# A change to a kernel

A Trainium2 kernel in raw Bass. Each change is traced through the code before it is run; then its result is given, and at the end why.

## The inputs

From the reference program:

~~~python
kernel_name = 'mk_gnn_preln_d1_gnn_r64_739004'
_drawn_inputs = setup_inputs
def setup_inputs(seed: int=0):
    np.random.seed(seed)
    _w = jnp.asarray
    def _rec_inputs():
        import jax
        import jax.numpy as jnp
        _gk = jax.random.key(seed)
        x = -0.000202 + 1 * jax.random.normal(jax.random.fold_in(_gk, 1), (100000, 128), jnp.float32)
        _s = jax.random.randint(jax.random.fold_in(_gk, 2), (25000,), 0, 100000, jnp.int32)
        _d = jax.random.randint(jax.random.fold_in(_gk, 3), (25000,), 0, 100000, jnp.int32)
        _loop = jnp.arange(100000, dtype=jnp.int32)
        src = jnp.concatenate([_s, _d, _loop])
        dst = jnp.concatenate([_d, _s, _loop])
        _o = jnp.argsort(dst, stable=True)
        src = src[_o]
        dst = dst[_o]
        return (x, src, dst)
    x, src, dst = _rec_inputs()
    def _L0_gnn_setup():
        import jax, jax.numpy as jnp
        import numpy as np
        N_NODES = 50000
        N_EDGES = 12500
        D_IN, D_HID, D_OUT = (128, 256, 128)
        key = jax.random.key(seed)
        ks = jax.random.split(key, 12)
        s = lambda k, fi, fo: jax.random.normal(k, (fi, fo), jnp.float32) * (1.0 / np.sqrt(fi))
        return {'features': jax.random.normal(ks[0], (N_NODES, D_IN), jnp.float32), 'ws0': s(ks[1], D_IN, D_HID), 'wn0': s(ks[2], D_IN, D_HID), 'b0': jnp.zeros((D_HID,), jnp.float32), 'ws1': s(ks[3], D_HID, D_HID), 'wn1': s(ks[4], D_HID, D_HID), 'b1': jnp.zeros((D_HID,), jnp.float32), 'ws2': s(ks[5], D_HID, D_OUT), 'wn2': s(ks[6], D_HID, D_OUT), 'b2': jnp.zeros((D_OUT,), jnp.float32), 'src': jax.random.randint(ks[7], (N_EDGES,), 0, N_NODES, jnp.int32), 'dst': jax.random.randint(ks[8], (N_EDGES,), 0, N_NODES, jnp.int32)}
    _L0_gnn_all = _L0_gnn_setup()
    _L0_gnn_in = {k: v for k, v in _L0_gnn_all.items() if k in ('ws0', 'wn0', 'b0', 'ws1', 'wn1', 'b1', 'ws2', 'wn2', 'b2')}
    del _L0_gnn_all
    return {'x': x, 'src': src, 'dst': dst, 'L0_gnn_ws0': _L0_gnn_in['ws0'], 'L0_gnn_wn0': _L0_gnn_in['wn0'], 'L0_gnn_b0': _L0_gnn_in['b0'], 'L0_gnn_ws1': _L0_gnn_in['ws1'], 'L0_gnn_wn1': _L0_gnn_in['wn1'], 'L0_gnn_b1': _L0_gnn_in['b1'], 'L0_gnn_ws2': _L0_gnn_in['ws2'], 'L0_gnn_wn2': _L0_gnn_in['wn2'], 'L0_gnn_b2': _L0_gnn_in['b2']}
def setup_inputs(seed=0):
    import zlib
    import numpy as np
    out = dict(_drawn_inputs(seed))
    spreads = {'L0_gnn_b0': (0.0, 0.1), 'L0_gnn_b1': (0.0, 0.1), 'L0_gnn_b2': (0.0, 0.1)}
    factors = {}
    for name, (base, spread) in spreads.items():
        noise = np.random.default_rng([zlib.crc32(name.encode()), seed]).standard_normal(out[name].shape)
        drawn = base * np.exp(spread * noise) if base else spread * noise
        out[name] = jnp.asarray(drawn.astype(out[name].dtype))
    for name, factor in factors.items():
        out[name] = (out[name] * factor).astype(out[name].dtype)
    return out
~~~

## The kernel

This version passes the check below. Parts that the changes do not touch are left out, as marked.

~~~python
import concourse.bass as bass
from concourse import mybir
from contextlib import ExitStack
FP32 = mybir.dt.float32
FP32R = mybir.dt.float32r
I32 = mybir.dt.int32
ALU = mybir.AluOpType
ACT = mybir.ActivationFunctionType
AX = mybir.AxisListType
P = 128
N_NODES = 100000
N_EDGES = 150000
D = 128
H = 256
PAIR = 2 * P
SLOTS = 4
# ... lines 17 to 24 stand in the diff
N_ROWS = NODE_TILES * P
N_PAD = 3 * TRIPLES * P
GROUP = 4 * P
GROUPS = N_ROWS // GROUP
ROW = 60
ROWS = N_EDGES // ROW
WIN = 300
SHARED_FROM = SHARED * TRIPLES
SHARED_CHUNK = SHARED_FROM // TP
SHARED_CHUNKS = CHUNKS - SHARED_CHUNK
EP = 125
# ... lines 36 to 46 stand in the diff
        self.n = use * slots + slot if not looped or slot else use * slots
        self.half = slot % 2
    def back(self, lag):
        at = self.slot - lag
        rounds = at // self.slots
# ... lines 52 to 56 left out
def peeled(step, first, last, total, slots=SLOTS):
    for n in range(first, last):
        step(Step(n // slots, n % slots, total, False, slots))
def looped(eng, step, first_use, last_use, total, slots=SLOTS):
    with eng.Fori(first_use, last_use) as i:
        for slot in range(slots):
            step(Step(i, slot, total, True, slots))
def pipeline(eng, step, total, lag, rounds=2, slots=SLOTS):
    assert lag < rounds * slots and total % slots == 0
    peeled(step, 0, rounds * slots, total, slots)
    looped(eng, step, rounds, total // slots, total, slots)
    peeled(step, total, total + lag, total, slots)
def build(nc, x, src, dst, dst_starts, windows, ws0, wn0, b0, ws1, wn1, b1, ws2, wn2, b2, out):
    p_dram = nc.dram_tensor("p_rows", [N_ROWS, H], FP32).ap()
    q_dram = nc.dram_tensor("q_rows", [N_ROWS, H], FP32).ap()
    z_dram = nc.dram_tensor("z_rows", [N_ROWS, D], FP32).ap()
    h0_sums = nc.dram_tensor("h0_sums", [N_ROWS, D], FP32).ap()
    p_sums = nc.dram_tensor("p_sums", [N_ROWS, H], FP32).ap()
    z_sums = nc.dram_tensor("z_sums", [N_ROWS, D], FP32).ap()
    y_dram = nc.dram_tensor("y_rows", [N_PAD, D], FP32).ap()
# ... lines 77 to 79 left out
    with ExitStack() as ctx:
        def sb(name, shape, dt=FP32):
            return ctx.enter_context(nc.sbuf_tensor(name, shape, dt))
        def sem(name):
            return ctx.enter_context(nc.semaphore(name))
# ... lines 85 to 90 left out
        ident = sb("ident", [P, P])
# ... lines 92 to 100 left out
        slot_index = sb("slot_index", [P, TILES], I32)
        slot_node = sb("slot_node", [P, TILES])
# ... lines 103 to 105 left out
        fast = sb("fast", [P, 1])
        general_flag = sb("general_flag", [1, 1], I32)
        layer_mem = sb("layer_mem", [P, LAYER_MEM])
        taken = [0]
        def part(a, b):
            at = taken[0]
# ... lines 112 to 117 left out
        WIDE = CHUNKS * WIN
# ... lines 119 to 129 left out
        win_mem = sb("win_mem", [P, CHUNKS * 2 * WIN], I32)
        win = win_mem[0:TP, :].rearrange("p (c e w) -> p c e w", c=CHUNKS, e=2)
        win_dst, win_src = win[:, :, 0, :], win[:, :, 1, :]
        wf_loop, wf_own, wf_next, wf_rank, wf_apart = (wide_part(i) for i in range(1, 6))
        wf_key_mem = sb("wf_key_mem", [P, GE_MEM])
        wf_key = wf_key_mem[0:TP, 0:WIDE].rearrange("p (c w) -> p c w", c=CHUNKS)
        loop_count = sb("loop_count", [TP, 1])
        nodes_in = sb("nodes_in", [TP, CHUNKS])
        nodes_total = sb("nodes_total", [TP, 1])
        keys = sb("keys", [TP, CHUNKS, P])
        keys_t = sb("keys_t", [P, TILES])
        empty_t = sb("empty_t", [P, TILES])
        key_i = sb("key_i", [P, TILES], I32)
        node_i = sb("node_i", [P, TILES], I32)
# ... lines 144 to 152 stand in the diff
        stored_rows = [sb(f"stored_rows{i}", [P, 2 * H]) for i in range(SLOTS)]
# ... lines 154 to 194 left out
        def ge_part(rows, width):
            at = ge_taken[0]
# ... lines 197 to 221 left out
        ps_agg, ps_turn = (ctx.enter_context(nc.psum_tensor(f"ps_{k}", [P, 512], FP32)) for k in ("agg", "turn"))
        ps_hid = [ctx.enter_context(nc.psum_tensor(f"ps_hid{i}", [P, 512], FP32)) for i in range(2)]
        ps_out = [ctx.enter_context(nc.psum_tensor(f"ps_out{i}", [P, 1024], FP32)) for i in range(2)]
        row_sums = [ps_agg[:, :], ps_turn[:, :], ps_hid[0][:, :], ps_hid[1][:, :]]
        l1_turn = [ps_out[0][:, i * 512:(i + 1) * 512] for i in range(2)]
# ... lines 227 to 232 stand in the diff
        dst_loaded, starts_loaded, counted = sem("dst_loaded"), sem("starts_loaded"), sem("counted")
# ... lines 234 to 241 stand in the diff
        padding_stored = sem("padding_stored")
# ... lines 243 to 272 left out
                    self.degree_done = sem("degree_done")
# ... lines 274 to 297 left out
        ge_nodes_set, ge_nodes_off = sem("ge_nodes_set"), sem("ge_nodes_off")
# ... lines 299 to 305 left out
        def all_stored(eng, stored, per_slot):
            for one in stored:
                eng.wait_ge(one, per_slot * 16)
        SLOT_USES = PAIRS // SLOTS
        TRIPLE_USES = TRIPLES // SLOTS
        CHUNK_ORDER = [c for one in zip(range(ACT_CHUNKS, CHUNKS), range(ACT_CHUNKS)) for c in one]
# ... lines 312 to 317 stand in the diff
            sp.dma_start(starts_b, dst_starts.rearrange("(a n) -> a n", a=1).to_broadcast([TP, ROWS])
# ... lines 319 to 328 left out
            sp.dma_start(weights[:, W2:W2 + 2, 0:D], wn2.rearrange("(k p) n -> p k n", p=P)).then_inc(w_loaded, 16)
            sp.dma_start(weights[:, W2:W2 + 2, D:2 * D], ws2.rearrange("(k p) n -> p k n", p=P)).then_inc(w_loaded, 16)
# ... lines 331 to 334 left out
            sp.dma_start(y_dram[N_ROWS:N_PAD, :].rearrange("(j p) f -> p j f", p=P),
                         ones[:, :].rearrange("p (a f) -> p a f", a=1).to_broadcast([P, 3 * TRIPLES - NODE_TILES, D])
                         ).then_inc(padding_stored, 16)
            def general(pass_no):
# ... lines 339 to 344 stand in the diff
                                     zero_rows[:, 0:NODE_TILES]).then_inc(ge_zeroed, 16)
# ... lines 346 to 348 left out
                    with sp.Fori(0, GROUPS) as i:
# ... lines 350 to 353 left out
                        sp.sem_inc(sp_may_load, 1)
                    sp.sem_inc(ge_cleared, 1)
                    if pass_no > 0:
                        rows, added = [None, (q_dram, p_sums), (y_dram, z_sums)][pass_no]
# ... lines 358 to 419 left out
        def _(pool):
# ... lines 421 to 426 left out
            for q in range(2):
                pool.memset(h_nbr[q][:, :, D:D + 2], 1.0).then_inc(nbr_cleared, 1)
            pool.memset(inv_degree[:, NODE_TILES:TILES], 1.0).then_inc(nbr_cleared, 1)
# ... lines 430 to 436 left out
            last_row = pool.snap(limit)
# ... lines 438 to 443 stand in the diff
                pool.wait_ge(ge_cleared, pass_no + 1)
                with_degree = pass_no == 0
                puts = 2 if with_degree else 1
                with pool.Fori(0, EW) as i:
                    pool.wait_ge(ge_index, i + (pass_no * EW + 1))
                    pool.sem_inc(pool_may_go, 1)
# ... lines 450 to 470 left out
                    pool.sem_inc(pool_may_go, 1)
                if pass_no == 0:
                    pool.wait_ge(ge_index_set, 1)
# ... lines 474 to 480 stand in the diff
                            pool.wait_ge(L0.gathered[first.slot], first.use * 32)
                        pool.tensor_copy(gather_at[first.slot][:, 0:2], slot_index[:, bass.ds(first.n * 2, 2)]
                                         ).then_inc(L0.index_copied, 1)
                    s = first.back(1)
                    if s.live():
                        if s.has(SLOTS):
                            pool.wait_ge(L0.normed, s.back(SLOTS).n + 1)
                        pool.wait_ge(L0.index_copied, s.n + 1)
                        pool.sem_inc(pool_may_go, 1)
                        for j in range(2):
                            pool.indirect_dma_start(raw[s.slot][0:rows, 2 + j, :], None, table,
                                                    bass.IndirectOffsetOnAxis(gather_at[s.slot][0:rows, j:j + 1], axis=0),
                                                    bounds_check=last_row, oob_is_err=False
                                                    ).then_inc(L0.gathered[s.slot], 16)
                    t, u = first.back(2), first.back(3)
                    if t.live():
                        pool.wait_ge(L0.moments_ready, t.n + 1)
                        pool.tensor_tensor(minus_mean[t.half][:, :], moments[t.half][:, :, 0], minus_ones[:, :], ALU.mult
                                           ).then_inc(L0.mean_turned, 1)
                        pool.wait_ge(L0.mean_turned, t.n + 1)
                        pool.wait_ge(L0.rstd_ready, t.n + 1)
                        if t.has(2):
                            pool.wait_ge(L0.normed, t.back(2).n + 1)
                        pool.tensor_tensor(shift[t.half][:, :], minus_mean[t.half][:, :], rstd[t.half][:, :], ALU.mult
                                           ).then_inc(L0.shift_ready, 1)
                    if u.live():
                        two = bass.ds(u.n * 2, 2)
# ... lines 508 to 514 stand in the diff
                        pool.wait_ge(freed, s.back(SLOTS).n + 1)
                    pool.wait_ge(layer.index_copied, s.n + 1)
                    pool.sem_inc(pool_may_go, 1)
# ... lines 518 to 523 left out
            def triple_gathers(s):
# ... lines 525 to 527 left out
                pool.sem_inc(pool_may_go, 1)
                for j in range(SHARED):
                    pool.indirect_dma_start(triple_rows_in[s.slot][:, j, :], None, z_dram,
                                            bass.IndirectOffsetOnAxis(gather_at[s.slot][:, j:j + 1], axis=0),
                                            bounds_check=last_row, oob_is_err=False
                                            ).then_inc(L2.gathered[s.slot], 16)
            pool.wait_ge(flag_set, 1)
# ... lines 535 to 543 stand in the diff
            all_stored(pool, L0.stored, 2 * SLOT_USES)
            general(1)
            gathers(L1, p_dram, nbr, L1.summed, H)
# ... lines 547 to 550 left out
        def _(act):
# ... lines 552 to 554 left out
            for c in range(ACT_CHUNKS):
                if c:
                    act.wait_ge(counted, c)
                act.activation(scratch_act, starts_b, ACT.Sign, scale=-1.0, bias=from_first[:, c:c + 1],
                               accum_out=below[:, c:c + 1]).then_inc(counted, 1)
            act.wait_ge(w_loaded, 16 * 7)
            act.activation(w_hi[:, :, :], weights[:, :, :], ACT.Copy).then_inc(w_hi_ready, 1)
            act.wait_ge(win_gathered, 16 * CHUNKS)
            act.wait_ge(counted, ACT_CHUNKS)
# ... lines 564 to 567 left out
            for c in range(CHUNKS):
                act.activation(wf_rank[:, c, :], win_dst[:, c, :], ACT.Identity, bias=tile_base[:, c:c + 1]
# ... lines 570 to 577 stand in the diff
                if not s.live():
                    return
                act.wait_ge(layer.gathered[s.slot], (s.use + 1) * 32)
# ... lines 581 to 584 left out
            def layer0(general):
                def step(first):
# ... lines 587 to 698 left out
        def _(dve):
# ... lines 700 to 713 left out
            def own_step(ins):
                done[0] += 1
                ins.then_inc(prep, 1)
                dve.wait_ge(prep, done[0])
# ... lines 718 to 746 left out
            dve.wait_ge(win_gathered, 16 * CHUNKS)
            dve.wait_ge(counted, ACT_CHUNKS)
# ... lines 749 to 752 left out
            dve.wait_ge(ranked, CHUNKS)
            own_step(dve.scalar_tensor_tensor(wf_own, wf_apart, P / 2, wf_own, op0=ALU.is_lt, op1=ALU.mult))
            own_step(dve.tensor_tensor(wf_loop, wf_own, wf_next, ALU.mult))
            dve.sem_inc(loops_found, 1)
# ... lines 757 to 824 stand in the diff
                    with_degree = pass_no == 0
# ... lines 826 to 875 left out
                    if pass_no > 0:
                        with dve.Fori(0, NODE_TILES) as i:
# ... lines 878 to 881 left out
                            if pass_no == 1:
                                made.then_inc(ge_q_made, 1)
                                dve.tensor_scalar(ge_alone[:, :], ge_base[:, bass.ds(i, 1)], 0.0, None,
                                                  op0=ALU.is_equal).then_inc(ge_q_made, 1)
# ... lines 886 to 890 left out
                    if pass_no == 1:
                        dve.memset(slot_node[:, :], -float(SENTINEL)).then_inc(ge_nodes_off, 1)
# ... lines 893 to 904 stand in the diff
                if s.has(SLOTS):
                    dve.wait_ge(L1.gathered[s.slot], s.use * 32)
                dve.tensor_copy(gather_at[s.slot][:, 0:2], slot_index[:, bass.ds(s.n * 2, 2)]
# ... lines 908 to 917 left out
            def means(layer, s, width, added):
# ... lines 919 to 921 left out
                for j in range(2):
                    last = dve.scalar_tensor_tensor(agg[s.half][:, j, 0:width],
                                                    row_sums[s.slot][:, j * H:j * H + width],
                                                    inv_degree[:, bass.ds(s.n * 2 + j, 1)],
# ... lines 926 to 932 stand in the diff
                    dve.wait_ge(L0.gathered[t.slot], (t.use + 1) * 32)
# ... lines 934 to 964 left out
                if s.live():
                    dve.wait_ge(L0.summed, s.n + 1)
                    if s.has(2):
# ... lines 968 to 973 stand in the diff
                                             rows[:, :, 0:D], op0=ALU.mult, op1=ALU.add).then_inc(L0.own_added, 1)
                    dve.wait_ge(L0.degree_done, s.n + 1)
                    dve.reciprocal(inv_degree[:, two], degree[s.half][:, :]).then_inc(L0.recip_done, 1)
                if t.live():
                    dve.wait_ge(L0.p_ready, t.n + 1)
                    dve.wait_ge(L0.scale_ready, t.n + 1)
                    for j in range(2):
                        last = dve.scalar_tensor_tensor(q_out[t.slot][:, j, :], p_out[t.slot][:, j, :],
# ... lines 982 to 993 left out
                if t.live():
# ... lines 995 to 997 left out
                    dve.tensor_tensor(hid_lo[t.half][:, :, :], h1[t.half][:, :, :],
# ... lines 999 to 1005 stand in the diff
                nbr_lo_part(L1, first.back(4), L1_SPLIT, H)
# ... lines 1007 to 1017 left out
                if t.live():
# ... lines 1019 to 1021 left out
                    for j in range(2):
                        last = dve.scalar_tensor_tensor(y_out[t.slot][:, j, :], z_out[t.slot][:, j, :],
# ... lines 1024 to 1032 left out
            def layer2(first):
# ... lines 1034 to 1039 left out
                if s.live():
# ... lines 1041 to 1047 left out
                    for j in range(3):
                        last = dve.scalar_tensor_tensor(y_plus_sums[s.half][:, j, :],
# ... lines 1050 to 1054 left out
                if t.live():
                    dve.wait_ge(L2.x_added, t.n + 1)
                    dve.wait_ge(L2.y_added, t.n + 1)
                    if t.has(SLOTS):
                        dve.wait_ge(L2.stored[t.slot], t.use * 16)
                    dve.tensor_tensor(triple_out[t.slot], x_plus_b2[t.half], y_plus_sums[t.half],
                                      ALU.add).then_inc(L2.rows_ready, 1)
            dve.tensor_copy(b2_held, b2_rows[:, :]).then_inc(L2.b2_put, 1)
            dve.wait_ge(L2.b2_put, 1)
            pipeline(dve, layer2, TRIPLES, 6, rounds=3)
# ... lines 1065 to 1085 stand in the diff
                    with_degree = pass_no == 0
                    fetches = 3 if with_degree else 2
                    first = pass_no * EW
                    with pe.Fori(0, EW) as i:
                        pe.wait_ge(ge_spread, i + (first + 1))
                        nc.tensor.matmul(ps_hid[1][0:EP, 0:EP], ge_dst_b[:, :], ident[0:EP, 0:EP],
                                         is_transpose=True, start=True, stop=True).then_inc(ge_turned, 1)
# ... lines 1093 to 1100 left out
            pe.wait_ge(flag_set, 1)
            pe.wait_ge(nbr_cleared, SLOTS + 3)
            general(0)
            def product(o, pairs):
                terms = [t for (a_hi, a_lo), (b_hi, b_lo) in pairs
                         for t in ((a_hi, b_hi), (a_hi, b_lo), (a_lo, b_hi))]
# ... lines 1107 to 1113 stand in the diff
                    if t.has(2):
                        pe.wait_ge(L0.h1_made, t.back(2).n + 1)
                    for m in range(2):
                        out_features = slice(m * P, (m + 1) * P)
                        last = product(ps_hid[t.half][:, m * PAIR:(m + 1) * PAIR],
                                       [((w_hi[:, W0 + k, out_features], w_lo[:, W0 + k, out_features]),
                                         (cat_hi[t.half][:, k, :], cat_lo[t.half][:, k, :])) for k in range(2)])
                    last.then_inc(L0.hid_done, 1)
                t = s.back(2)
                if t.live():
                    pe.wait_ge(L0.selected, t.n + 1)
                    pe.wait_ge(L0.normed, t.n + 1)
# ... lines 1126 to 1131 stand in the diff
                    last.then_inc(L0.summed, 1)
                t = s.back(3)
                if t.live():
                    pe.wait_ge(L0.agg_ready, t.n + 1)
                    if t.has(1):
                        pe.wait_ge(L0.lo_ready, t.back(1).n + 1)
                    for j in range(2):
                        for k, rows in enumerate((h_own[t.half], agg[t.half])):
                            at = k * PAIR + j * P
                            last = nc.tensor.matmul(ps_turn[:, at:at + P], rows[:, j, 0:D], ident[:, :],
                                                    is_transpose=True, start=True, stop=True)
                    last.then_inc(L0.turned, 1)
                t = s.back(5)
                if t.live():
                    pe.wait_ge(L0.h1_lo_ready, t.n + 1)
                    if t.has(2):
                        pe.wait_ge(L0.rows_ready, t.back(2).n + 1)
                    for j in range(2):
                        nodes = slice(j * P, (j + 1) * P)
                        last = product(ps_out[t.half][:, j * 2 * H:(j + 1) * 2 * H], [
                            ((hid_hi[t.half][:, m, nodes], hid_lo[t.half][:, m, nodes]),
# ... lines 1153 to 1159 stand in the diff
                    pe.wait_ge(L1.nbr_split, s.n + 1)
                    pe.wait_ge(L1.gathered[s.slot], (s.use + 1) * 32)
# ... lines 1162 to 1187 left out
                if t.live():
# ... lines 1189 to 1191 left out
                    for m in range(2):
                        for j in range(2):
                            at = m * PAIR + j * P
# ... lines 1195 to 1244 left out
~~~

## The check

Each version is built for the chip and then run in the instruction-level simulator with its race detector on. The run must end, and the outputs must be finite and agree with the reference within bounds. A version can fail by a data race, a semaphore race, a deadlock, NaN or inf, wrong values, a read of memory that it has not written, or a refusal by the build. The simulator fills memory that was never written with NaN and refuses most reads of bytes that still belong to an earlier tile.

## Change 1, to the kernel above

~~~diff
--- before.py
+++ after.py
@@ -17,8 +17,8 @@
 PAIRS = -(-N_NODES // (PAIR * SLOTS)) * SLOTS
 NODE_TILES = 2 * PAIRS
 SHARED = 2
-CHUNKS = 7
-ACT_CHUNKS = 4
+CHUNKS = 9
+ACT_CHUNKS = 5
 TRIPLES = -(-NODE_TILES // (3 * SLOTS)) * SLOTS
 TP = -(-3 * TRIPLES // CHUNKS)
 TILES = CHUNKS * TP
@@ -36,11 +36,13 @@
 EW = N_EDGES // EP
 SENTINEL = 1 << 20
 EPS = 1e-5
-ROUNDS = 13
+ROUNDS = 14
 SLOT_ROWS = P
+CHUNK_USES = TP // (2 * SLOTS)
+ROUND_USES = ROUNDS // 2
 L1_SPLIT = 1
-LAYER_MEM = 12600
-GE_MEM = 2400
+LAYER_MEM = 16200
+GE_MEM = 2700
 class Step:
     def __init__(self, use, slot, total, looped, slots):
         self.use, self.slot, self.total, self.looped, self.slots = use, slot, total, looped, slots
@@ -144,9 +146,12 @@
         shared_keys = sb("shared_keys", [TP, SHARED * SHARED_CHUNKS, P])
         triple_index = sb("triple_index", [P, TRIPLES * SHARED], I32)
         triple_node = sb("triple_node", [P, TRIPLES * 2 * SHARED])
-        spare = [layer_mem[:, 4096 + i * SHARED_FROM:4096 + (i + 1) * SHARED_FROM] for i in range(4)]
-        shared_t, shared_empty = spare[0], spare[1]
-        shared_i, merged_i = (t.bitcast(I32) for t in spare[2:4])
+        spare = [win_mem[:, 1712 + i * SHARED_FROM:1712 + (i + 1) * SHARED_FROM] for i in range(4)]
+        shared_t, shared_empty = (t.bitcast(FP32) for t in spare[0:2])
+        shared_i, merged_i = spare[2:4]
+        best_now = [sb(f"best_now{i}", [TP, 8]) for i in range(2)]
+        edge_count = sb("edge_count", [TP, CHUNKS])
+        over = sb("over", [TP, CHUNKS + 2 * SHARED_CHUNKS])
         faults = sb("faults", [P, 8])
         fault_sum = sb("fault_sum", [P, 1])
         loaded_rows = [sb(f"loaded_rows{i}", [P, 2 * H]) for i in range(SLOTS)]
@@ -227,6 +232,7 @@
         l1_out = [ps_out[1][:, i * 512:(i + 1) * 512] for i in range(2)]
         x_plus_b2 = [ps_out[0][:, i * 512:i * 512 + 3 * D].rearrange("p (j f) -> p j f", j=3) for i in range(2)]
         b2_held = ps_out[1][:, 0:D]
+        strips = [ps_agg[:, D + 2 + j * H:D + 2 + j * H + TP] for j in range(2)]
         w_loaded, bias_loaded = sem("w_loaded"), sem("bias_loaded")
         iota_made, const_made = sem("iota_made"), sem("const_made")
         w_hi_ready, w_ready = sem("w_hi_ready"), sem("w_ready")
@@ -234,8 +240,10 @@
         rows_found, win_gathered = sem("rows_found"), sem("win_gathered")
         ranked, loops_found, loops_counted = sem("ranked"), sem("loops_found"), sem("loops_counted")
         shared_made, shared_turned = sem("shared_made"), sem("shared_turned")
+        edges_found, edges_counted = sem("edges_found"), sem("edges_counted")
+        tables_made, keys_put, strips_read, shared_read = (
+            sem("tables_made"), sem("keys_put"), sem("strips_read"), sem("shared_read"))
         prep = sem("prep")
-        keys_copied = sem("keys_copied")
         keys_ready, keys_taken, keys_turned = sem("keys_ready"), sem("keys_taken"), sem("keys_turned")
         faults_ready, faults_summed, flag_set = sem("faults_ready"), sem("faults_summed"), sem("flag_set")
         rows_made, base_turned = sem("rows_made"), sem("base_turned")
@@ -312,6 +320,13 @@
         CHUNK_ORDER += [c for c in range(CHUNKS) if c not in CHUNK_ORDER]
         GENERAL = [(x, h0_sums, D), (p_dram, p_sums, H), (z_dram, z_sums, D)]
         ZERO_ROWS = 4 * P
+        def chunk_uses(c):
+            return c * CHUNK_USES, min((c + 1) * CHUNK_USES, SLOT_USES)
+        def run_uses(eng, step, first, last, peel):
+            split = min(max(first, peel), last)
+            peeled(step, first * SLOTS, split * SLOTS, PAIRS)
+            if split < last:
+                looped(eng, step, split, last, PAIRS)
         block = ctx.enter_context(nc.Block())
         @block.sync
         def _(sp):
@@ -339,6 +354,7 @@
                 table, sums, width = GENERAL[pass_no]
                 with sp.If(sp.value_load(general_flag[0:1, 0:1], min_val=0, max_val=1) != 0):
                     if pass_no == 0:
+                        sp.wait_ge(tables_made, 1)
                         sp.dma_start(src_all[:, :], src_flat).then_inc(ge_loaded, 16)
                         sp.wait_ge(ge_zero_made, 1)
                         sp.dma_start(degree_dram.rearrange("(a p c) o -> a p (c o)", a=1, p=P)[0],
@@ -438,6 +454,7 @@
             def general_sums(pass_no):
                 table, sums, width = GENERAL[pass_no]
                 if pass_no == 0:
+                    pool.wait_ge(tables_made, 1)
                     pool.memset(zero_rows[:, :], 0.0).then_inc(ge_zero_made, 1)
                     pool.iota(slot_index[:, :], pattern=[[P, TILES]], base=0, channel_multiplier=1
                               ).then_inc(ge_index_set, 1)
@@ -474,7 +491,7 @@
             def general(pass_no):
                 with pool.If(pool.value_load(general_flag[0:1, 0:1], min_val=0, max_val=1) != 0):
                     general_sums(pass_no)
-            def layer0_gathers(table, rows):
+            def layer0_gathers(table, rows, by_chunk):
                 def step(first):
                     if first.live():
                         if first.has(SLOTS):
@@ -508,7 +525,13 @@
                         pool.wait_ge(L0.recip_done, u.n + 1)
                         pool.tensor_tensor(self_scale[:, two], inv_degree[:, two], fast[:, :].to_broadcast([P, 2]),
                                            ALU.mult).then_inc(L0.scale_ready, 1)
-                pipeline(pool, step, PAIRS, 3)
+                if not by_chunk:
+                    pipeline(pool, step, PAIRS, 3)
+                    return
+                for c in range(CHUNKS):
+                    pool.wait_ge(tables_made, c + 1)
+                    run_uses(pool, step, *chunk_uses(c), 2)
+                peeled(step, PAIRS, PAIRS + 3, PAIRS)
             def gathers(layer, table, rows_in, freed, width):
                 def gather(s):
                     if s.has(SLOTS):
@@ -535,9 +558,9 @@
             pool.wait_ge(nbr_cleared, SLOTS + 3)
             with pool.If(pool.value_load(general_flag[0:1, 0:1], min_val=0, max_val=1) != 0):
                 general_sums(0)
-                layer0_gathers(h0_sums, P)
+                layer0_gathers(h0_sums, P, False)
             with pool.Else():
-                layer0_gathers(x, SLOT_ROWS)
+                layer0_gathers(x, SLOT_ROWS, True)
             for q in range(SLOTS):
                 pool.memset(nbr[q][:, :, :], 0.0).then_inc(nbr_cleared, 1)
             pool.wait_ge(nbr_cleared, SLOTS + 3 + SLOTS)
@@ -570,8 +593,10 @@
                                ).then_inc(ranked, 1)
             act.wait_ge(loops_found, 1)
             act.activation(wf_next, wf_loop, ACT.Copy, accum_out=loop_count[:, :]).then_inc(loops_counted, 1)
-            act.wait_ge(keys_turned, 1)
-            act.activation(keys_t[:, 4 * TP:TILES], l1_turn[1][:, 0:(CHUNKS - 4) * TP], ACT.Copy).then_inc(keys_copied, 1)
+            act.wait_ge(edges_found, 1)
+            for c in range(CHUNKS):
+                act.activation(wf_apart[:, c, :], wf_own[:, c, :], ACT.Copy, accum_out=edge_count[:, c:c + 1]
+                               ).then_inc(edges_counted, 1)
             def flagged():
                 return act.value_load(general_flag[0:1, 0:1], min_val=0, max_val=1) != 0
             def nbr_hi_part(layer, s, tiles, width):
@@ -757,68 +782,100 @@
             dve.wait_ge(ranked, 2 * CHUNKS)
             dve.scalar_tensor_tensor(wf_key[:, :, :], win_src, float(P), wf_rank, op0=ALU.mult, op1=ALU.add)
             own_step(dve.scalar_tensor_tensor(wf_own, wf_apart, P / 2, wf_loop, op0=ALU.is_lt, op1=ALU.subtract))
+            dve.sem_inc(edges_found, 1)
             own_step(dve.tensor_tensor(wf_key[:, :, :], wf_key[:, :, :], wf_own, ALU.mult))
             dve.memset(keys[:, :, ROUNDS * 8:P], 0.0)
-            for r in range(ROUNDS):
-                best = [keys[:, c, r * 8:(r + 1) * 8] for c in range(CHUNKS)]
-                for c in range(CHUNKS):
-                    if r:
-                        dve.wait_ge(keys_taken, (r - 1) * CHUNKS + c + 1)
-                    dve.max(best[c], wf_key[:, c, :]).then_inc(keys_ready, 1)
-                if r < ROUNDS - 1:
-                    for c in range(CHUNKS):
-                        dve.wait_ge(keys_ready, r * CHUNKS + c + 1)
-                        dve.match_replace(wf_key[:, c, :], best[c], wf_key[:, c, :], 0.0).then_inc(keys_taken, 1)
-            dve.wait_ge(keys_ready, ROUNDS * CHUNKS)
-            for j in range(SHARED):
-                for q in range(SHARED_CHUNKS):
-                    ranks = len(range(j, P, SHARED))
-                    last = dve.tensor_copy(shared_keys[:, j * SHARED_CHUNKS + q, P - ranks:P][:, ::-1],
-                                           keys[:, SHARED_CHUNK + q, j::SHARED])
-            last.then_inc(shared_made, 1)
             dve.tensor_scalar(below[:, :], wf_rank[:, :, WIN - 1], P + 1.0, None, op0=ALU.is_lt)
             dve.wait_ge(loops_counted, 1)
-            dve.tensor_tensor(faults[0:TP, 2:3], nodes_total[:, :], loop_count[:, :], ALU.not_equal)
-            own_step(dve.reduce_max(faults[0:TP, 4:5], keys[:, :, ROUNDS * 8 - 1], AX.X))
+            own_step(dve.tensor_tensor(faults[0:TP, 2:3], nodes_total[:, :], loop_count[:, :], ALU.not_equal))
             dve.reduce_sum(faults[0:TP, 3:4], below[:, :], AX.X)
-            dve.wait_ge(keys_turned, 1)
-            own_step(dve.tensor_copy(keys_t[:, 0:4 * TP], l1_turn[0][:, 0:4 * TP]))
-            dve.wait_ge(keys_copied, 1)
-            own_step(dve.tensor_scalar(key_i[:, :], keys_t[:, :], -1.0, None, op0=ALU.add))
-            dve.tensor_scalar(slot_index[:, :], key_i[:, :], 7, None, op0=ALU.logical_shift_right)
+            for r in range(ROUNDS):
+                best = keys[:, 0, r * 8:(r + 1) * 8]
+                if r:
+                    dve.wait_ge(keys_taken, r)
+                dve.max(best, wf_key[:, 0, :]).then_inc(keys_ready, 1)
+                dve.wait_ge(keys_ready, r + 1)
+                dve.match_replace(wf_key[:, 0, :], best, wf_key[:, 0, :], 0.0).then_inc(keys_taken, 1)
+                if r == 7:
+                    dve.wait_ge(edges_counted, CHUNKS)
+                    dve.tensor_scalar(over[:, 0:CHUNKS], edge_count[:, :], 8.0 * ROUNDS - 0.5, None, op0=ALU.is_gt)
+                    for j in range(SHARED):
+                        at = CHUNKS + j * SHARED_CHUNKS
+                        last = dve.scalar_tensor_tensor(
+                            over[:, at:at + SHARED_CHUNKS], edge_count[:, j * SHARED_CHUNKS:(j + 1) * SHARED_CHUNKS], 2.0,
+                            edge_count[:, SHARED_CHUNK:CHUNKS], op0=ALU.mult, op1=ALU.add)
+                    own_step(last)
+                    own_step(dve.tensor_scalar(over[:, CHUNKS:], over[:, CHUNKS:], 2.0 * P + 0.5, None, op0=ALU.is_gt))
+                    dve.reduce_max(faults[0:TP, 4:5], over[:, :], AX.X).then_inc(faults_ready, 1)
+                if r == 10:
+                    dve.wait_ge(faults_summed, 1)
+                    own_step(dve.reduce_sum(fault_sum[:, :], ps_out[1][:, 0:8], AX.X))
+                    dve.tensor_scalar(fast[:, :], fault_sum[:, :], 0.0, None, op0=ALU.is_equal)
+                    own_step(dve.tensor_scalar(general_flag[:, :], fault_sum[0:1, :], 0.0, None, op0=ALU.is_gt))
+                    dve.sem_inc(flag_set, 1)
+            def read_strips(c):
+                dve.wait_ge(keys_turned, c + 1)
+                own_step(dve.tensor_copy(keys_t[:, c * TP:(c + 1) * TP], strips[0]))
+                if c >= SHARED_CHUNK:
+                    shared_column_turned(c, 0).then_inc(strips_read, 1)
+            def read_last_strip(c):
+                dve.wait_ge(shared_turned, c - SHARED_CHUNK + 1)
+                shared_column_turned(c, 1).then_inc(shared_read, 1)
+            def chunk_tables(c):
+                tiles = slice(c * TP, (c + 1) * TP)
+                dve.tensor_scalar(empty_t[:, tiles], keys_t[:, tiles], 0.0, -float(SENTINEL), op0=ALU.is_equal,
+                                  op1=ALU.mult)
+                own_step(dve.tensor_scalar(key_i[:, tiles], keys_t[:, tiles], -1.0, None, op0=ALU.add))
+                dve.tensor_scalar(slot_index[:, tiles], key_i[:, tiles], 7, None, op0=ALU.logical_shift_right)
+                own_step(dve.tensor_scalar(node_i[:, tiles], key_i[:, tiles], P - 1, None, op0=ALU.bitwise_and))
+                dve.tensor_tensor(slot_node[:, tiles], node_i[:, tiles], empty_t[:, tiles], ALU.add
+                                  ).then_inc(tables_made, 1)
+                dve.wait_ge(tables_made, c + 1)
+            read_strips(0)
+            chunk_tables(0)
+            def round_of(c, h):
+                def begin(use):
+                    dve.max(best_now[h][:, :], wf_key[:, c, :]).then_inc(keys_ready, 1)
+                    n = use * 2 + (h - (c - 1) * 2 * CHUNK_USES)
+                    dve.wait_ge(keys_ready, n + (ROUNDS * c + 1))
+                    dve.tensor_copy(keys[:, c, bass.ds(n * 8, 8)], best_now[h][:, :]).then_inc(keys_put, 1)
+                    dve.match_replace(wf_key[:, c, :], best_now[h][:, :], wf_key[:, c, :], 0.0).then_inc(keys_taken, 1)
+                def end(use):
+                    n = use * 2 + (h - (c - 1) * 2 * CHUNK_USES)
+                    dve.wait_ge(keys_taken, n + (ROUNDS * c + 1))
+                    dve.wait_ge(keys_put, n + (ROUNDS * (c - 1) + 1))
+                return begin, end
+            def shared_columns(c):
+                for j in range(SHARED):
+                    ranks = len(range(j, P, SHARED))
+                    last = dve.tensor_copy(shared_keys[:, j * SHARED_CHUNKS + c - SHARED_CHUNK, P - ranks:P][:, ::-1],
+                                           keys[:, c, j::SHARED])
+                last.then_inc(shared_made, 1)
+            def shared_column_turned(c, j):
+                at = j * TRIPLES + (c - SHARED_CHUNK) * TP
+                return dve.tensor_copy(shared_t[:, at:at + TP], strips[1 - j])
             n_own = SHARED_FROM
-            dve.wait_ge(shared_turned, 1)
-            skipped = SHARED_FROM - SHARED_CHUNK * TP
-            for j in range(SHARED):
-                last = dve.tensor_copy(shared_t[:, j * TRIPLES:(j + 1) * TRIPLES],
-                                       ps_hid[j][:, skipped:skipped + TRIPLES])
-            own_step(last)
-            own_step(dve.scalar_tensor_tensor(shared_empty[:, :], keys_t[:, 0:n_own], 0.0, shared_t[:, :],
-                                              op0=ALU.is_gt, op1=ALU.mult))
-            dve.reduce_max(faults[:, 5:6], shared_empty[:, :], AX.X).then_inc(faults_ready, 1)
-            own_step(dve.tensor_scalar(empty_t[:, :], keys_t[:, :], 0.0, -float(SENTINEL), op0=ALU.is_equal,
-                                       op1=ALU.mult))
-            dve.wait_ge(faults_summed, 1)
-            own_step(dve.reduce_sum(fault_sum[:, :], ps_out[1][:, 0:8], AX.X))
-            dve.tensor_scalar(fast[:, :], fault_sum[:, :], 0.0, None, op0=ALU.is_equal)
-            own_step(dve.tensor_scalar(general_flag[:, :], fault_sum[0:1, :], 0.0, None, op0=ALU.is_gt))
-            dve.sem_inc(flag_set, 1)
-            own_step(dve.tensor_scalar(node_i[:, :], key_i[:, :], P - 1, None, op0=ALU.bitwise_and))
-            own_step(dve.tensor_tensor(slot_node[:, :], node_i[:, :], empty_t[:, :], ALU.add))
-            own_step(dve.tensor_tensor(keys_t[:, 0:n_own], keys_t[:, 0:n_own], shared_t[:, :], ALU.add))
-            dve.tensor_scalar(merged_i[:, :], keys_t[:, 0:n_own], -1.0, None, op0=ALU.add)
-            dve.tensor_scalar(shared_i[:, :], shared_t[:, :], -1.0, None, op0=ALU.add)
-            own_step(dve.tensor_scalar(shared_empty[:, :], shared_t[:, :], 0.0, -float(SENTINEL), op0=ALU.is_equal,
-                                       op1=ALU.mult))
-            dve.tensor_scalar(triple_index[:, :].rearrange("p (s j) -> p j s", j=SHARED),
-                              merged_i[:, :].rearrange("p (j s) -> p j s", j=SHARED), 7, None,
-                              op0=ALU.logical_shift_right)
-            own_step(dve.tensor_scalar(shared_i[:, :], shared_i[:, :], P - 1, None, op0=ALU.bitwise_and))
             blocks = triple_node[:, :].rearrange("p (s b) -> p b s", b=2 * SHARED)
-            dve.tensor_copy(blocks[:, 0:SHARED, :], slot_node[:, 0:n_own].rearrange("p (j s) -> p j s", j=SHARED))
-            own_step(dve.tensor_tensor(blocks[:, SHARED:2 * SHARED, :],
-                                       shared_i[:, :].rearrange("p (j s) -> p j s", j=SHARED),
-                                       shared_empty[:, :].rearrange("p (j s) -> p j s", j=SHARED), ALU.add))
+            def merge_keys():
+                dve.wait_ge(shared_read, SHARED_CHUNKS)
+                own_step(dve.tensor_tensor(keys_t[:, 0:n_own], keys_t[:, 0:n_own], shared_t[:, :], ALU.add))
+            def integer_keys():
+                dve.tensor_scalar(merged_i[:, :], keys_t[:, 0:n_own], -1.0, None, op0=ALU.add)
+                own_step(dve.tensor_scalar(shared_i[:, :], shared_t[:, :], -1.0, None, op0=ALU.add))
+            def triple_indices():
+                dve.tensor_scalar(shared_empty[:, :], shared_t[:, :], 0.0, -float(SENTINEL), op0=ALU.is_equal,
+                                  op1=ALU.mult)
+                own_step(dve.tensor_scalar(triple_index[:, :].rearrange("p (s j) -> p j s", j=SHARED),
+                                           merged_i[:, :].rearrange("p (j s) -> p j s", j=SHARED), 7, None,
+                                           op0=ALU.logical_shift_right))
+            def own_blocks():
+                own_step(dve.tensor_scalar(shared_i[:, :], shared_i[:, :], P - 1, None, op0=ALU.bitwise_and))
+                own_step(dve.tensor_copy(blocks[:, 0:SHARED, :],
+                                         slot_node[:, 0:n_own].rearrange("p (j s) -> p j s", j=SHARED)))
+            def shared_blocks():
+                own_step(dve.tensor_tensor(blocks[:, SHARED:2 * SHARED, :],
+                                           shared_i[:, :].rearrange("p (j s) -> p j s", j=SHARED),
+                                           shared_empty[:, :].rearrange("p (j s) -> p j s", j=SHARED), ALU.add))
             def general(pass_no):
                 table, sums, width = GENERAL[pass_no]
                 with dve.If(dve.value_load(general_flag[0:1, 0:1], min_val=0, max_val=1) != 0):
@@ -893,12 +950,13 @@
                         dve.wait_ge(ge_nodes_off, 1)
                     if with_degree:
                         dve.memset(triple_node[:, :], -float(SENTINEL)).then_inc(ge_nodes_set, 1)
+                        dve.memset(triple_index[:, :], 0).then_inc(ge_nodes_set, 1)
                         dve.wait_ge(ge_base_loaded, 16)
                         dve.wait_ge(ge_index_set, 1)
                         dve.tensor_scalar(base_degree[:, 0:NODE_TILES], ge_base[:, :], 1.0, None, op0=ALU.max)
                         dve.tensor_scalar(slot_node[:, 0:NODE_TILES], ge_base[:, :], 0.0, iota_col[:, :], op0=ALU.mult,
                                           op1=ALU.add).then_inc(ge_nodes_set, 1)
-                        dve.wait_ge(ge_nodes_set, 2)
+                        dve.wait_ge(ge_nodes_set, 3)
             def copies_index(s):
                 if not s.live():
                     return
@@ -926,7 +984,7 @@
                                                     added[:, j, 0:width], op0=ALU.mult, op1=ALU.add)
                 last.then_inc(layer.agg_ready, 1)
             general(0)
-            def layer0(first):
+            def layer0(first, with_sums=None):
                 t = first.back(1)
                 if t.live():
                     dve.wait_ge(L0.own_loaded[t.slot], (t.use + 1) * 16)
@@ -968,6 +1026,8 @@
                         dve.wait_ge(L0.turned, s.back(2).n + 1)
                     two = bass.ds(s.n * 2, 2)
                     rows = ps_agg[:, :].rearrange("p (j f) -> p j f", j=2)
+                    if with_sums:
+                        with_sums()
                     dve.scalar_tensor_tensor(degree[s.half][:, :], rows[:, :, D], fast[:, :], base_degree[:, two],
                                              op0=ALU.mult, op1=ALU.add).then_inc(L0.degree_done, 1)
                     dve.scalar_tensor_tensor(agg[s.half][:, :, 0:D], h_own[s.half][:, :, :], fast[:, :],
@@ -999,7 +1059,43 @@
                                       hid_hi[t.half][:, :, :].bitcast(FP32), ALU.subtract).then_inc(L0.h1_lo_ready, 1)
             dve.wait_ge(nbr_cleared, SLOTS + 3)
             dve.wait_ge(bias_loaded, 32)
-            pipeline(dve, layer0, PAIRS, 6, rounds=3)
+            def layer0_by_chunk():
+                for k in range(CHUNKS):
+                    first, last = chunk_uses(k)
+                    c = k + 1
+                    if c == CHUNKS:
+                        pieces = [merge_keys, integer_keys, triple_indices, own_blocks, shared_blocks]
+                        for n in range(first * SLOTS, first * SLOTS + 2 * len(pieces)):
+                            if (n - first * SLOTS) % 2 == 0:
+                                pieces[(n - first * SLOTS) // 2]()
+                            peeled(layer0, n, n + 1, PAIRS)
+                        rest = first + -(-2 * len(pieces) // SLOTS)
+                        peeled(layer0, first * SLOTS + 2 * len(pieces), rest * SLOTS, PAIRS)
+                        run_uses(dve, layer0, rest, last, 3)
+                        continue
+                    halves = [round_of(c, h) for h in range(2)]
+                    def step(s):
+                        begin, end = halves[s.slot // 2]
+                        (end if s.slot % 2 else begin)(s.use)
+                        layer0(s)
+                    run_uses(dve, step, first, first + ROUND_USES, 3)
+                    at = (first + ROUND_USES) * SLOTS
+                    if c >= SHARED_CHUNK:
+                        shared_columns(c)
+                    peeled(layer0, at, at + 1, PAIRS)
+                    peeled(lambda s: layer0(s, lambda: read_strips(c)), at + 1, at + 2, PAIRS)
+                    chunk_tables(c)
+                    peeled(layer0, at + 2, at + 3, PAIRS)
+                    if c >= SHARED_CHUNK:
+                        peeled(lambda s: layer0(s, lambda: read_last_strip(c)), at + 3, at + SLOTS, PAIRS)
+                    else:
+                        peeled(layer0, at + 3, at + SLOTS, PAIRS)
+                    run_uses(dve, layer0, first + ROUND_USES + 1, last, 3)
+                peeled(layer0, PAIRS, PAIRS + 6, PAIRS)
+            with dve.If(dve.value_load(general_flag[0:1, 0:1], min_val=0, max_val=1) != 0):
+                pipeline(dve, layer0, PAIRS, 6, rounds=3)
+            with dve.Else():
+                layer0_by_chunk()
             general(1)
             def layer1(first):
                 copies_index(first)
@@ -1065,21 +1161,29 @@
         @block.tensor
         def _(pe):
             pe.wait_ge(const_made, 2)
-            pe.wait_ge(keys_ready, ROUNDS * CHUNKS)
-            for c in range(CHUNKS):
-                at = (c % 4) * TP
-                last = nc.tensor.matmul(l1_turn[c // 4][:, at:at + TP], keys[:, c, :], ident[0:TP, 0:TP],
-                                        is_transpose=True, start=True, stop=True)
-            last.then_inc(keys_turned, 1)
-            pe.wait_ge(shared_made, 1)
-            for j in range(SHARED):
-                for q in range(SHARED_CHUNKS):
-                    last = nc.tensor.matmul(ps_hid[j][:, q * TP:(q + 1) * TP], shared_keys[:, j * SHARED_CHUNKS + q, :],
-                                            ident[0:TP, 0:TP], is_transpose=True, start=True, stop=True)
-            last.then_inc(shared_turned, 1)
             pe.wait_ge(faults_ready, 1)
             nc.tensor.matmul(ps_out[1][:, 0:8], ones[:, :], faults[:, :], start=True, stop=True
                              ).then_inc(faults_summed, 1)
+            def turn_chunk(c):
+                if c:
+                    pe.wait_ge(keys_put, ROUNDS * c)
+                    pe.wait_ge(tables_made, c)
+                else:
+                    pe.wait_ge(keys_ready, ROUNDS)
+                if c > SHARED_CHUNK:
+                    pe.wait_ge(shared_read, c - SHARED_CHUNK)
+                last = nc.tensor.matmul(strips[0], keys[:, c, :], ident[0:TP, 0:TP], is_transpose=True,
+                                        start=True, stop=True)
+                if c >= SHARED_CHUNK:
+                    pe.wait_ge(shared_made, c - SHARED_CHUNK + 1)
+                    last = nc.tensor.matmul(strips[1], shared_keys[:, c - SHARED_CHUNK, :], ident[0:TP, 0:TP],
+                                            is_transpose=True, start=True, stop=True)
+                last.then_inc(keys_turned, 1)
+            def turn_shared(c):
+                pe.wait_ge(strips_read, c - SHARED_CHUNK + 1)
+                nc.tensor.matmul(strips[0], shared_keys[:, SHARED_CHUNKS + c - SHARED_CHUNK, :], ident[0:TP, 0:TP],
+                                 is_transpose=True, start=True, stop=True).then_inc(shared_turned, 1)
+            turn_chunk(0)
             def general(pass_no):
                 table, sums, width = GENERAL[pass_no]
                 with pe.If(pe.value_load(general_flag[0:1, 0:1], min_val=0, max_val=1) != 0):
@@ -1107,7 +1211,7 @@
                 for n, (a, b) in enumerate(terms):
                     ins = nc.tensor.matmul(o, a, b, start=n == 0, stop=n == len(terms) - 1)
                 return ins
-            def layer0(s):
+            def layer0(s, ahead_of_sums=None):
                 t = s.back(4)
                 if t.live():
                     pe.wait_ge(L0.lo_ready, t.n + 1)
@@ -1126,6 +1230,8 @@
                     if t.has(1):
                         pe.wait_ge(L0.degree_done, t.back(1).n + 1)
                         pe.wait_ge(L0.own_added, t.back(1).n + 1)
+                    if ahead_of_sums:
+                        ahead_of_sums()
                     for j in range(2):
                         last = nc.tensor.matmul(ps_agg[:, j * H:j * H + D + 2], select[t.half][:, j, :].bitcast(FP32),
                                                 h_nbr[t.half][:, j, :], start=True, stop=True)
@@ -1153,7 +1259,28 @@
                              tuple(w[:, W1 + 2 * m:W1 + 2 * m + 2, :].rearrange("p t n -> p (t n)") for w in (w_hi, w_lo)))
                             for m in range(2)])
                     last.then_inc(L0.dense_done, 1)
-            pipeline(pe, layer0, PAIRS, 5)
+            def layer0_by_chunk():
+                for k in range(CHUNKS):
+                    first, last = chunk_uses(k)
+                    c = k + 1
+                    if c == CHUNKS:
+                        run_uses(pe, layer0, first, last, 2)
+                        continue
+                    run_uses(pe, layer0, first, first + ROUND_USES, 2)
+                    at = (first + ROUND_USES) * SLOTS
+                    peeled(layer0, at, at + 1, PAIRS)
+                    peeled(lambda s: layer0(s, lambda: turn_chunk(c)), at + 1, at + 2, PAIRS)
+                    peeled(layer0, at + 2, at + 3, PAIRS)
+                    if c >= SHARED_CHUNK:
+                        peeled(lambda s: layer0(s, lambda: turn_shared(c)), at + 3, at + SLOTS, PAIRS)
+                    else:
+                        peeled(layer0, at + 3, at + SLOTS, PAIRS)
+                    run_uses(pe, layer0, first + ROUND_USES + 1, last, 2)
+                peeled(layer0, PAIRS, PAIRS + 5, PAIRS)
+            with pe.If(pe.value_load(general_flag[0:1, 0:1], min_val=0, max_val=1) != 0):
+                pipeline(pe, layer0, PAIRS, 5)
+            with pe.Else():
+                layer0_by_chunk()
             general(1)
             def layer1(s):
                 if s.live():
~~~

### Trace

1. Hunks in order.
- Constants: CHUNKS 7 to 9, ACT_CHUNKS 4 to 5, ROUNDS 13 to 14, CHUNK_USES and ROUND_USES new, LAYER_MEM 16200, GE_MEM 2700.
- `spare` moves from `layer_mem` to `win_mem`; `best_now`, `edge_count`, `over` are new.
- `strips` are two column ranges of `ps_agg`; semaphores `edges_found`, `edges_counted`, `tables_made`, `keys_put`, `strips_read`, `shared_read` arrive and `keys_copied` goes.
- `chunk_uses` and `run_uses` are helpers. SP and Pool general paths wait `tables_made` 1. Pool gathers run chunk by chunk.
- ACT counts edges instead of copying `keys_t`.
- DVE sorts chunk 0 before layer 0 and chunks 1 to 8 inside it; the general path also clears `triple_index`.
- PE turns one chunk at a time.

2. Sizes. PAIRS = 98*4 = 392, NODE_TILES = 784, TRIPLES = 264, TP = 792/9 = 88, TILES = 792. SHARED_FROM = 528, SHARED_CHUNK = 6 exactly, SHARED_CHUNKS = 3. CHUNK_USES = 11: 88 tiles are 44 pairs, 11 uses of 4. SLOT_USES = 98, so chunk 8 covers uses 88 to 97. WIDE = 2700; six parts are 16200 and `wf_key` fits 2700. `spare` ends at 1712 + 2112 = 3824, below 5400. The increases are about 21 KiB per partition (14400 + 4800 + 1200 + 1024 bytes, and little else); the whole sum cannot be formed from the printed lines.

3. Does `spare` overwrite live window data? `win_src` and `win_dst` are last read by `wf_rank` and the `wf_key` build, both finished before `own_step` on `wf_key`. The first write to `shared_t` is at chunk 6. No printed name shares those columns; lines 154 to 194 are hidden.

4. Chunk 0 rounds. Each r increments `keys_ready` and `keys_taken` once, reaching 14 and 14. `max` at r waits `keys_taken` >= r, and `match_replace` waits `keys_ready` r+1. At r=7 DVE waits `edges_counted` 9. ACT supplies it after `edges_found`, which DVE raised before the rounds. PE waits `faults_ready` 1, raised at r=7, and answers with `faults_summed`, awaited at r=10. PE reaches `keys_ready` 14 only after that matmul. No cycle.

5. ACT writes `wf_apart` while counting. DVE's last read of `wf_apart` is inside the `own_step` before `edges_found`. The later `wf_own` accesses on both engines are reads. `flag_set` comes after `edges_counted` 9, so the Pool gathers behind it find the counting finished.

6. Fault tests. Capacity is 112 keys against 111.5. For shared tiles, own + ceil(shared/2) must be at most 128. The test is 2*own + shared > 256.5; an odd shared count gives at most 255 when it passes, so rank 0's extra key fits. `over` has 9 + 6 columns, all written before `reduce_max`. Column 5 of `faults` loses its writer. Columns 6 and 7 have no printed writer either and are summed by the passing version too, so a hidden clear covers at least those; its extent is unseen.

7. Rounds inside layer 0. n = 2*use + h - 22(c-1). For c=1, uses 0 to 6 give n 0 to 13; for c=8, use 77 gives 154 - 154 = 0 and use 83 gives 12 and 13. `keys_ready` and `keys_taken` already hold 14c; both waits are 14c + n + 1. `keys_put` starts at 0 for c=1, and its wait is 14(c-1) + n + 1. Slots 0 and 1 are begin and end of h=0, slots 2 and 3 of h=1. Every end waits for both the copy and the replacement, so the next `max` reads a finished `wf_key` and overwrites a finished `best_now`. The wait between `max` and `tensor_copy` closes the same-engine stale read that the Trainium skill's Vector page warns of.

8. Trip coverage. DVE chunk 0: pairs 0 to 11 peeled, uses 3 to 6 looped, use 7 peeled in four steps, uses 8 to 10 looped. The last chunk peels 352 to 361 around five pieces, then 362 and 363, then uses 91 to 97, then 392 to 397. PE runs the same with peel 2 and tail 5; Pool calls `run_uses` once per chunk with peel 2, and has tail 3. No pair is dropped or doubled.

9. Are tables ready in time? Chunk 1's tables come at pair step 30. Pool blocks on `tables_made` 2 only before step 44. At step 43 it has issued gathers through pair 42, so DVE's step 30 is not starved. For chunk 8 the numbers are 338 and 352. `chunk_tables` waits out its own result before a later select on DVE.

10. PSUM. `strips` cover columns 130:218 and 386:474 of `ps_agg`; sums use 0:130 and 256:386. They are disjoint but share the bank, so engine order matters. PE turns inside `ahead_of_sums`, after `degree_done` and `own_added` of the preceding pair. DVE reads after `L0.summed`, and PE's next write waits `own_added`, which DVE issues behind the strip reads in its FIFO. Every matmul into `ps_agg` in layer 0 has `start=True`; the PSUM page's cleared has_written bits hurt only an open accumulation group, and `ps_agg` has none there.

11. Can the hooks deadlock? At step at+1 PE turns ahead of pair at-1's sums and needs pair at-2's `degree_done`. DVE must therefore call `read_strips` for pair at-1, meaning its `s` is `first.back(2)`. If `s` were `back(3)`, DVE would block on `keys_turned` before emitting pair at-2's `degree_done`, and PE would wait on that for ever. The line defining `s` lies in 934 to 964, hidden. The printed PE stage uses `back(2)`, DVE's moments use `back(1)` and Pool's use of `recip_done` is `back(3)`, which is compatible with `back(2)`. No printed line shows a mismatch.

12. Shared strips. For c=6, PE waits `keys_put` 84 and `tables_made` 6, writes `strips[0]`, then waits `shared_made` 1, writes `strips[1]` and raises `keys_turned` to 7; DVE waits 7. `strips_read` 1 allows `turn_shared` at step at+3, and `read_last_strip` waits `shared_turned` 1. For c=7, PE waits `shared_read` 1. Columns j*264 + (c-6)*88 fill all 528. `merge_keys` waits `shared_read` 3. `strips[1-j]` matches what PE wrote.

13. Merging adds to `keys_t` after `slot_index` and `slot_node` were derived, so those tables stay intact. Each piece ends in `own_step`; `merged_i`, `shared_i` and `shared_empty` are complete before their readers.

14. General path. Only chunk 0 is sorted; SP and Pool wait `tables_made` 1 before reusing memory. `ge_nodes_set` is 3 with three increments. DVE, PE and Pool all branch on `general_flag` after `flag_set`.

15. Weighing. The riskiest access is the strip written beside the sums in `ps_agg`, closed by `pe.wait_ge(L0.own_added, t.back(1).n + 1)` and the FIFO position of `read_strips`. The residual risk is the hidden stage number of DVE's `s`, then total space. No fault follows from the printed lines, so the forecast is a pass.

Verdict before the run: it passes the check (chance of passing: 73 in 100).

### Result

The version passed the check.

## Why change 1 passed

A near version failed with a data race:

~~~text
PsumBankConflict: PSUM bank conflict (core 0): DVE READ(ps_agg) and the earlier PE WRITE(ps_agg) both use PSUM bank 0, partitions 0-31, and nothing orders them: the earlier instruction is PE instruction #749 and engine DVE is only synchronized with PE instructions through #732.
Prior Instruction I-14527 :  PE Matmult wait:S[tables_made]>=1 out=[dt.float32@ps_agg_set+130:[[512, 128], [1, 88]]] in=[dt.float32@ident_set:[[128, 88], [1, 88]], dt.float32@keys_set+128:[[1152, 88], [1, 128]]] start_tensor_calc=True stop_tensor_calc=True is_transpose=True tile_size=(128, 128) tile_position=(0, 0)  update:S[keys_turned]++1
[cut]
~~~

From that version to this one (the hunks that bear on the fault; one other is left out):

~~~diff
--- before.py
+++ after.py
@@ -814,8 +814,14 @@
                     own_step(dve.tensor_scalar(general_flag[:, :], fault_sum[0:1, :], 0.0, None, op0=ALU.is_gt))
                     dve.sem_inc(flag_set, 1)
+            def read_strips(c):
+                dve.wait_ge(keys_turned, c + 1)
+                own_step(dve.tensor_copy(keys_t[:, c * TP:(c + 1) * TP], strips[0]))
+                if c >= SHARED_CHUNK:
+                    shared_column_turned(c, 0).then_inc(strips_read, 1)
+            def read_last_strip(c):
+                dve.wait_ge(shared_turned, c - SHARED_CHUNK + 1)
+                shared_column_turned(c, 1).then_inc(shared_read, 1)
             def chunk_tables(c):
                 tiles = slice(c * TP, (c + 1) * TP)
-                dve.wait_ge(keys_turned, c + 1)
-                own_step(dve.tensor_copy(keys_t[:, tiles], strips[0]))
                 dve.tensor_scalar(empty_t[:, tiles], keys_t[:, tiles], 0.0, -float(SENTINEL), op0=ALU.is_equal,
                                   op1=ALU.mult)
@@ -978,5 +985,5 @@
                 last.then_inc(layer.agg_ready, 1)
             general(0)
-            def layer0(first):
+            def layer0(first, with_sums=None):
                 t = first.back(1)
                 if t.live():
@@ -1020,4 +1027,6 @@
                     two = bass.ds(s.n * 2, 2)
                     rows = ps_agg[:, :].rearrange("p (j f) -> p j f", j=2)
+                    if with_sums:
+                        with_sums()
                     dve.scalar_tensor_tensor(degree[s.half][:, :], rows[:, :, D], fast[:, :], base_degree[:, two],
                                              op0=ALU.mult, op1=ALU.add).then_inc(L0.degree_done, 1)
@@ -1074,12 +1083,12 @@
                     if c >= SHARED_CHUNK:
                         shared_columns(c)
-                    peeled(layer0, at, at + 2, PAIRS)
+                    peeled(layer0, at, at + 1, PAIRS)
+                    peeled(lambda s: layer0(s, lambda: read_strips(c)), at + 1, at + 2, PAIRS)
                     chunk_tables(c)
+                    peeled(layer0, at + 2, at + 3, PAIRS)
                     if c >= SHARED_CHUNK:
-                        shared_column_turned(c, 0).then_inc(strips_read, 1)
-                    peeled(layer0, at + 2, at + SLOTS, PAIRS)
-                    if c >= SHARED_CHUNK:
-                        dve.wait_ge(shared_turned, c - SHARED_CHUNK + 1)
-                        shared_column_turned(c, 1).then_inc(shared_read, 1)
+                        peeled(lambda s: layer0(s, lambda: read_last_strip(c)), at + 3, at + SLOTS, PAIRS)
+                    else:
+                        peeled(layer0, at + 3, at + SLOTS, PAIRS)
                     run_uses(dve, layer0, first + ROUND_USES + 1, last, 3)
                 peeled(layer0, PAIRS, PAIRS + 6, PAIRS)
@@ -1203,5 +1212,5 @@
                     ins = nc.tensor.matmul(o, a, b, start=n == 0, stop=n == len(terms) - 1)
                 return ins
-            def layer0(s):
+            def layer0(s, ahead_of_sums=None):
                 t = s.back(4)
                 if t.live():
@@ -1222,4 +1231,6 @@
                         pe.wait_ge(L0.degree_done, t.back(1).n + 1)
                         pe.wait_ge(L0.own_added, t.back(1).n + 1)
+                    if ahead_of_sums:
+                        ahead_of_sums()
                     for j in range(2):
                         last = nc.tensor.matmul(ps_agg[:, j * H:j * H + D + 2], select[t.half][:, j, :].bitcast(FP32),
@@ -1259,9 +1270,10 @@
                     at = (first + ROUND_USES) * SLOTS
                     peeled(layer0, at, at + 1, PAIRS)
-                    turn_chunk(c)
-                    peeled(layer0, at + 1, at + 3, PAIRS)
+                    peeled(lambda s: layer0(s, lambda: turn_chunk(c)), at + 1, at + 2, PAIRS)
+                    peeled(layer0, at + 2, at + 3, PAIRS)
                     if c >= SHARED_CHUNK:
-                        turn_shared(c)
-                    peeled(layer0, at + 3, at + SLOTS, PAIRS)
+                        peeled(lambda s: layer0(s, lambda: turn_shared(c)), at + 3, at + SLOTS, PAIRS)
+                    else:
+                        peeled(layer0, at + 3, at + SLOTS, PAIRS)
                     run_uses(pe, layer0, first + ROUND_USES + 1, last, 2)
                 peeled(layer0, PAIRS, PAIRS + 5, PAIRS)
~~~

The tightest place is `ps_agg`: the new `strips` use columns 130:218 and 386:474 beside the sums in 0:130 and 256:386. Disjoint columns give no protection. The Trainium skill's PSUM page says two engines on the same bank and quadrant collide even at different addresses, and the message applies that rule to bank 0.

In the near version `turn_chunk(c)` stood between two `layer0` steps on PE. Its matmul into `ps_agg_set+130`, fed from `keys_set+128` (chunk 1), carried the wait `tables_made`>=1. No wait on that pair's `degree_done` or `own_added` stood between the sums of pair 26 and the turn after step 28. DVE was synchronized only through PE #732 and could read `ps_agg` while #749 wrote it. That the read was of those sums is likely; the message names no DVE instruction.

Here `ahead_of_sums()` runs after `pe.wait_ge(L0.own_added, t.back(1).n + 1)`, so DVE has finished pair 26's reads before chunk 1's turn. The sums of pair 27 follow, and DVE enters `with_sums()` only past `dve.wait_ge(L0.summed, s.n + 1)`. Its strip reads precede that pair's `own_added`, which holds back PE's next `ps_agg` write. `turn_shared` sits at the same hook and also waits `strips_read`. The simulator pass does not establish chip behaviour; that is not run.

The trace in hindsight. The forecast was right. Step 10 decided it: it required order by bank despite disjoint columns and named the `own_added` wait and the strip reads ahead of `own_added`, which are exactly what the near version lacked.

Step 8 is false where it says "PE runs the same": in the last chunk PE calls only `run_uses(pe, layer0, first, last, 2)`, looping uses 88 to 97, while DVE peels pairs 352 to 363. Coverage is still complete.

Step 11 rested on the left-out line defining DVE's `s`; a run without deadlock rules out the `back(3)` it feared. The space total in step 2 is settled by the build. Step 3's hidden users of `win_mem` and step 6's unseen clear of `faults` caused no failure in this run.

To carry over. When new data is put in unused columns of a PSUM bank that is already in use, check that every read or write by one engine waits for the other engine's last access to the same bank and quadrant, and place the new write after that wait and the new read before the next release.
